# A change to a kernel

A Trainium2 kernel in Tile. Each change is traced through the code before it is run; then its result is given, and at the end why.

## The inputs

From the reference program:

~~~python
kernel_name = 'mk_decoder_preln_d2_seqx_r4_3a4373'
~~~

The reference program's inputs, by name, type and shape:

~~~text
x: float32 [16, 112, 256]
ctx_1024: float32 [16, 375, 256]
L0_attn_Wq: float32 [256, 256]
L0_attn_bq: float32 [256]
L0_attn_Wk: float32 [256, 256]
L0_attn_bk: float32 [256]
L0_attn_Wv: float32 [256, 256]
L0_attn_bv: float32 [256]
L0_attn_Wo: float32 [256, 256]
L0_attn_bo: float32 [256]
L0_xattn_W_Q: float32 [256, 256]
L0_xattn_b_Q: float32 [256]
L0_xattn_W_K: float32 [256, 256]
L0_xattn_b_K: float32 [256]
L0_xattn_W_V: float32 [256, 256]
L0_xattn_b_V: float32 [256]
L0_xattn_W_O: float32 [256, 256]
L0_xattn_b_O: float32 [256]
L0_ffn_gate_w: float32 [256, 16]
L0_ffn_gate_b: float32 [16]
L0_ffn_shared_wg: float32 [256, 128]
L0_ffn_shared_wu: float32 [256, 128]
L0_ffn_shared_wd: float32 [128, 256]
L0_ffn_experts_wg: float32 [16, 256, 128]
L0_ffn_experts_wu: float32 [16, 256, 128]
L0_ffn_experts_wd: float32 [16, 128, 256]
L1_attn_W_qkv: float32 [256, 3072]
L1_attn_W_out: float32 [1024, 256]
L1_xattn_g1: float32 [256]
L1_xattn_b1: float32 [256]
L1_xattn_g2: float32 [256]
L1_xattn_b2: float32 [256]
L1_xattn_Wq: float32 [256, 512]
L1_xattn_Wkv: float32 [256, 1024]
L1_xattn_Wout: float32 [512, 256]
L1_xattn_bout: float32 [256]
L1_ffn_router_w: float32 [256, 8]
L1_ffn_router_b: float32 [8]
L1_ffn_w_c_fc: float32 [8, 256, 1024]
L1_ffn_b_c_fc: float32 [8, 1, 1024]
L1_ffn_w_gate: float32 [8, 256, 1024]
L1_ffn_b_gate: float32 [8, 1, 1024]
L1_ffn_w_c_proj: float32 [8, 1024, 256]
L1_ffn_b_c_proj: float32 [8, 1, 256]
~~~

## The kernel

This version passes the check below. Parts that the changes do not touch are left out, as marked.

~~~python
from contextlib import ExitStack
import numpy as np
import concourse.bass as bass
import concourse.tile as tile
from concourse import mybir
from concourse._compat import with_exitstack
F32 = mybir.dt.float32
U32 = mybir.dt.uint32
AF = mybir.ActivationFunctionType
ALU = mybir.AluOpType
AX = mybir.AxisListType
PSUM = bass.MemoryType.PSUM
DRAM = bass.MemoryType.DRAM
B, L, D = 16, 112, 256
S = 375
KC = 125
NKC = S // KC
# ... lines 18 to 25 left out
EPS_Z = 1e-6
BIG = 1e30
def _constants():
    p = np.arange(128)
    idx = (np.float32(np.pi / 2) * np.arange(1, L + 1, dtype=np.float32) / np.float32(L)).astype(np.float32)
# ... lines 31 to 37 stand in the diff
    )
    rows = lambda r: np.broadcast_to(np.asarray(r, np.float32)[None, :], (128, len(r)))
# ... lines 40 to 47 stand in the diff
        "rev8": rows(E1 - np.arange(E1)),
# ... lines 49 to 55 stand in the diff
                ((p[:, None] + 128 * i) % E0 == np.arange(B * E0)[None, :] % E0)
                & ((p[:, None] + 128 * i) // E0 < np.arange(B * E0)[None, :] // E0)
                for i in range(2)
            ],
            axis=1,
        ),
        "same": p[:, None] % E0 == np.arange(E0)[None, :],
        "full": rows(BLK * np.arange(NT // BLK)),
        "lower": rows((np.arange(E0)[None, :] < np.arange(E0)[:, None]).ravel()),
        "io_blk": rows(np.arange(NB0)),
        "row_id": 2 * p[:, None] + np.concatenate([2 * L * np.arange(B) + k for k in range(2)])[None, :],
# ... lines 67 to 69 left out
    for name, a in parts.items():
        at[name] = (o, a.shape[1])
        out.append(np.asarray(a, np.float32))
        o += a.shape[1]
    return np.ascontiguousarray(np.concatenate(out, axis=1)), at
CONSTS, CONST_AT = _constants()
@with_exitstack
def tile_decoder(ctx: ExitStack, tc: tile.TileContext, t: dict, out: bass.AP):
    nc = tc.nc
    def pool(stack, name, bufs, **kw):
        return stack.enter_context(tc.tile_pool(name=name, bufs=bufs, **kw))
    cp = pool(ctx, "const", 1)
# ... lines 82 to 106 stand in the diff
            mm(o, l, r, start=(i == 0), stop=(i == len(terms) - 1))
    def bcast(ap, n):
        return ap.unsqueeze(len(ap.shape)).to_broadcast(list(ap.shape) + [n])
    def over(ap, n):
# ... lines 111 to 121 stand in the diff
    ident = const("ident")
    ones = const("ones")
    eps = cp.tile([128, 1], F32, tag="eps", name="eps")
    nc.gpsimd.memset(eps, EPS_LN)
    power = cp.tile([128, NKC], F32, tag="power", name="power")
    nc.gpsimd.memset(power, -0.5)
    def rows_of(w):
        return w.rearrange("(c p) n -> p c n", p=128)
    WR = 6144
    w_all = wp.tile([128, 3 * WR], F32, tag="w", name="w_all")
    def load_w(at, parts):
        views, o = [], at
        for w in parts:
            c, k = w.shape[0] // 128, w.shape[1]
            v = w_all[:, o : o + c * k].rearrange("p (c n) -> p c n", c=c)
            nc.sync.dma_start(v, rows_of(w))
# ... lines 138 to 177 stand in the diff
    cr = cp.tile([KC, B * NKC], F32, tag="cr", name="cr")
    cstack = ExitStack()
    cxp = pool(cstack, "cx", 2)
    def load_ctx(b):
        cx = cxp.tile([KC, NKC, D], F32, tag="cx", name="cx")
# ... lines 183 to 233 stand in the diff
    def norm_one(lp, b, keep=None, affine=None, dst=None):
        if keep is None:
            mv = sm.tile([L, 2], F32, tag="nmv", name="nmv", bufs=4)
            r = sm.tile([L, 1], F32, tag="nr", name="nr", bufs=4)
        else:
            mv, r = keep[0][:, b, :], keep[1][:, b : b + 1]
        xn = lp.tile([L, D], F32, tag="xn", name="xn", bufs=2) if dst is None else dst
        stats_of(mv, x[:, b, :])
        rstd_pow(r, mv[:, 1:2])
        normed(xn, x[:, b, :], mv[:, 0:1], r)
        if affine is not None:
            mv2 = sm.tile([L, 2], F32, tag="nmv", name="nmv", bufs=4)
            r2 = sm.tile([L, 1], F32, tag="nr", name="nr", bufs=4)
            stats_of(mv2, xn)
# ... lines 248 to 254 stand in the diff
                nc.vector.tensor_copy(
                    xnT[:, :, b * L : (b + 1) * L], pt[:, : 2 * L].rearrange("p (c l) -> p c l", l=L)
                )
            else:
                for c in range(2):
                    nc.scalar.activation(
                        xnT[:, c, b * L : (b + 1) * L],
                        pt[:, c * L : (c + 1) * L],
                        AF.Identity,
                        bias=vec(affine[1] + c),
                        scale=vec(affine[0] + c),
                    )
        return to_xnT
    def xT(c, b, n=1):
        return xnT[:, c, b * L : (b + n) * L]
    def top_two(lp, v, n, rev):
        nb = v.shape[1]
# ... lines 272 to 275 left out
        for k in range(2):
            m, at, oh = b1(f"m{k}"), b1(f"at{k}"), bn(f"oh{k}")
            eq = bn("eq")
            nc.vector.tensor_reduce(m, cur, AX.X, ALU.max)
# ... lines 280 to 284 left out
            if k == 0:
                cur = bn("rest")
                nc.vector.scalar_tensor_tensor(
# ... lines 288 to 291 left out
                    ALU.mult,
                    ALU.add,
# ... lines 294 to 297 left out
    for c in range(2):
        for i, n in enumerate(("wg", "wu")):
# ... lines 300 to 304 left out
    nc.sync.dma_start(e3[:, :, 512:], t["L0_ffn_experts_wd"].rearrange("e p n -> p e n"))
    w_sh = w_all[:, 2 * WR + 4096 : 2 * WR + 4864]
    for i, n in enumerate(("wg", "wu")):
        nc.sync.dma_start(
            w_sh[:, i * 256 : (i + 1) * 256].rearrange("p (c n) -> p c n", c=2), rows_of(t[f"L0_ffn_shared_{n}"])
        )
    nc.sync.dma_start(w_sh[:, 512:], t["L0_ffn_shared_wd"])
    nc.sync.dma_start(call[:, first:], t["consts"][:, first:])
    RW = D + 2
    f0s = ExitStack()
    f0 = pool(f0s, "f0keep", 1)
    xrow = f0.tile([L, B, RW], F32, tag="xrow", name="xrow")
    lg = f0.tile([L, B, E0], F32, tag="lg", name="lg")
    fill = f0.tile([128, RW], F32, tag="fill", name="fill")
# ... lines 319 to 322 left out
    nc.gpsimd.tensor_copy(fill[:, D : D + 1], const("none_id"))
# ... lines 324 to 326 left out
    def swiglu(sp, pg, pu, n):
        sg = sp.tile([128, n], F32, tag=f"sg{n}", name="sg", bufs=3)
        nc.scalar.activation(sg, pg, AF.Silu)
        nc.vector.tensor_tensor(sg, sg, pu, ALU.mult)
        return sg
    cxs = {b: load_ctx(b) for b in range(2)}
    with ExitStack() as ph:
        lp = pool(ph, "a0", 2)
        l1 = pool(ph, "a0one", 1)
        wq, wk, wv, wo = w_attn0
        attnT = l1.tile([128, 2, L, B], F32, tag="attnT", name="attnT")
# ... lines 338 to 461 stand in the diff
        one16 = const("one16")
        for i in range(2):
            nc.gpsimd.memset(qz[i], 0.0)
            nc.gpsimd.memset(mx[i], 0.0)
            nc.gpsimd.memset(va[i], 0.0)
            nc.gpsimd.memset(va[i][:, :, :, 16:17], 1.0)
            nc.vector.memset(kz[i], 0.0)
            nc.vector.tensor_scalar(
                kz[i].rearrange("p q s -> p (q s)"), kz[i].rearrange("p q s -> p (q s)"), one16, None, ALU.add
            )
        def spread(dst, src):
            for g in range(NQ):
                for i in range(4):
                    p = 64 * (g % 2) + 16 * i
                    nc.sync.dma_start(dst[32 * i : 32 * i + 16, g, :], src[p : p + 16, g // 2, :])
        cTs = {}
        def prep(b, part):
            if part == 0:
                if b + 2 < B:
                    cxs[b + 2] = load_ctx(b + 2)
                cT = lp.tile([128, 2, S], F32, tag="cT", name="cT", bufs=1)
                for c in range(2):
                    pt = bank()
# ... lines 485 to 494 left out
                pq = bank()
# ... lines 496 to 505 left out
            if part == 1:
                cT = cTs[b]
                kn = lp.tile([128, 2, S], F32, tag="kn", name="kn", bufs=1)
                for hf in range(2):
                    pk = bank()
# ... lines 511 to 513 left out
            if part == 2:
                cT = cTs.pop(b)
                for j in range(NKC):
                    pv = bank()
# ... lines 518 to 528 left out
        def scores(b, g):
            ps = [bank() for _ in range(4)]
# ... lines 531 to 560 left out
        def values(b, g, pr):
            po = bank()
# ... lines 563 to 574 left out
        def divide(b):
            oq = oqs.pop(b)
            pt = bank()
# ... lines 578 to 587 left out
        def out_T(b):
            o = os_.pop(b)
            oT = lp.tile([128, 2, L], F32, tag="oT", name="oT")
            pt = bank()
# ... lines 592 to 595 left out
        def out_proj(b, oT):
            po = bank()
# ... lines 598 to 602 left out
        def logits(b):
            pl = bank()
# ... lines 605 to 614 left out
        def shared_down(g, act):
            for j in range(2):
                po = bank()
# ... lines 618 to 623 left out
        with tc.manual_schedule(engines={mybir.EngineType.PE}):
# ... lines 625 to 632 left out
            for n, (b, g) in enumerate(quads):
# ... lines 634 to 639 left out
                if b:
# ... lines 641 to 648 left out
                    if g == 3:
                        out_proj(b - 1, oT.pop(b - 1))
# ... lines 651 to 654 left out
                if behind is not None:
# ... lines 656 to 659 left out
            late.pop(0)()
# ... lines 661 to 669 left out
            late.pop(0)()
            logits(B - 1)
            a3 = shared_up(3)
            shared_down(3, a3)
    w_qkv = load_w(2 * WR, [t["L1_attn_W_qkv"][i] for i in range(3)])
# ... lines 675 to 681 stand in the diff
            nc.scalar.activation(lgf, lgf, AF.Exp, scale=-1.0)
            nc.vector.tensor_scalar(lgf, lgf, 1.0, None, ALU.add)
            nc.vector.reciprocal(lgf, lgf)
            (oh0, v0), (oh1, v1) = top_two(l1, lg, E0, const("rev16", L))
            flat = lambda a: a.rearrange("p b n -> p (b n)")
            both = one([L, B * E0], "both")
            nc.vector.tensor_add(both, flat(oh0), flat(oh1))
            pc = bank()
            for i in range(2):
                mm(pc[:, i * L : (i + 1) * L], both[:, i * 128 : (i + 1) * 128], ones[:L, :L], start=True, stop=True)
            cnt = one([128, 2, L], "cnt")
            nc.vector.tensor_copy(cnt.rearrange("p i l -> p (i l)"), pc[:, : 2 * L])
            pr = bank()
            later = const("later").rearrange("p (i n) -> p i n", i=2)
            mm_sum(
                pr[:L, : B * E0],
                [(const("before", L), both)] + [(cnt[:, i, :], later[:, i, :]) for i in range(2)],
            )
            pn = bank()
            mm_sum(pn[:L, :E0], [(cnt[:, i, :], const("same")) for i in range(2)])
            nt = one([L, E0, NT // BLK], "nt")
            nc.vector.tensor_tensor(
                nt, over(const("full", L), E0), bcast(pn[:L, :E0], NT // BLK), ALU.is_lt
            )
            nb, sb, end = one([L, E0], "nb"), one([L, E0], "sb"), one([L, E0], "end")
# ... lines 707 to 723 left out
            tot = one([L, B], "tot")
# ... lines 725 to 765 left out
            def turn(j):
                pt = bank()
                for c in range(2):
                    nc.tensor.transpose(pt[:, c * BLK : (c + 1) * BLK], xbs[j][:, c * 128 : (c + 1) * 128], ident)
                xTs[j] = lp.tile([128, 2 * BLK], F32, tag="bxT", name="bxT", bufs=3)
                nc.vector.tensor_copy(xTs[j], pt[:, : 2 * BLK])
# ... lines 772 to 780 left out
            def turn_act(j):
                pt = bank()
# ... lines 783 to 785 left out
            def down(j):
                xb = xbs.pop(j)
                po = bank()
# ... lines 789 to 791 left out
                to = lp.tile([BLK, 1], U32, tag="to", name="to", bufs=4)
# ... lines 793 to 798 left out
            for n in range(NB0 + 3):
                if n < NB0:
                    fetch(n + 5)
                    turn(n)
# ... lines 803 to 808 left out
    f0s.close()
    ffn1_units = [(hb, e) for hb in range(2) for e in range(E1)]
    def load_ffn1(n):
        if n < len(ffn1_units):
            e = ffn1_units[n][1]
            w_ffn1[n] = load_w(
                (n + 1) % 2 * WR, [t["L1_ffn_w_c_fc"][e], t["L1_ffn_w_gate"][e], t["L1_ffn_w_c_proj"][e]]
# ... lines 816 to 819 left out
    lg1 = cp.tile([L, B, E1], F32, tag="lg1", name="lg1")
    prob = [cp.tile([L, B], F32, tag=f"prob{k}", name=f"prob{k}") for k in range(2)]
    row = [cp.tile([L, B], U32, tag=f"row{k}", name=f"row{k}") for k in range(2)]
# ... lines 823 to 829 stand in the diff
        bs = slice(4 * q, 4 * q + 4)
        (oh0, v0), (oh1, v1) = top_two(lp, lg1[:, bs, :], E1, const("rev8", L))
        p0, ex = prob[0][:, bs], prob[1][:, bs]
        nc.vector.tensor_sub(ex, v1, v0)
        nc.scalar.activation(ex, ex, AF.Exp)
        nc.vector.tensor_scalar(p0, ex, 1.0, None, ALU.add)
        nc.vector.reciprocal(p0, p0)
# ... lines 837 to 843 stand in the diff
            b1 = lambda name: lp.tile([L, 4], F32, tag=f"rt_{name}", name=name, bufs=1)
            tmp = lp.tile([L, 4, E1], F32, tag="rt_tmp", name="tmp", bufs=1)
            for k in range(2):
                pos, ei, ok, rf = b1(f"pos{k}"), b1(f"ei{k}"), b1(f"ok{k}"), b1(f"rf{k}")
                o3 = (oh0, oh1)[k]
                nc.vector.tensor_tensor(
                    tmp, o3, pc[:L, 4 * k * E1 : 4 * (k + 1) * E1].rearrange("p (b n) -> p b n", n=E1), ALU.mult
                )
                nc.vector.tensor_reduce(pos, tmp, AX.X, ALU.add)
                nc.vector.tensor_tensor(tmp, o3, over(const("io8", L), 4), ALU.mult)
                nc.vector.tensor_reduce(ei, tmp, AX.X, ALU.add)
                nc.vector.tensor_scalar(ok, pos, CAP - 0.5, None, ALU.is_lt)
                nc.vector.tensor_scalar(pos, pos, float(CAP - 1), None, ALU.min)
                nc.vector.scalar_tensor_tensor(rf, ei, float(HS), pos, ALU.mult, ALU.add)
                nc.vector.tensor_tensor(row[k][:, bs], rf, const("base", L)[:, bs], ALU.add)
                nc.vector.scalar_tensor_tensor(pos, ei, float(CAP), pos, ALU.mult, ALU.add)
                nc.vector.scalar_tensor_tensor(pos, pos, 1.0, ok, ALU.add, ALU.mult)
                nc.vector.tensor_scalar(place[k][:, bs], pos, -1.0, None, ALU.add)
        return places
    def dispatch1(lp, b):
        slots = const("slots", L)
        dm = lp.tile([L, E1 * CAP], F32, tag="dm", name="dm", bufs=2)
        d1 = lp.tile([L, E1 * CAP], F32, tag="d1", name="d1", bufs=1)
        nc.vector.tensor_scalar(d1, slots, place[0][:, b : b + 1], None, ALU.is_equal)
        nc.vector.scalar_tensor_tensor(dm, slots, place[1][:, b : b + 1], d1, ALU.is_equal, ALU.add)
# ... lines 869 to 875 stand in the diff
            if c:
                nc.scalar.copy(dst, src)
            else:
                nc.vector.tensor_copy(dst, src)
# ... lines 880 to 886 stand in the diff
        late = []
        def evac(n, dst, src):
            if n % 2:
                nc.scalar.copy(dst, src)
            else:
                nc.vector.tensor_copy(dst, src)
        def project(oT, w, n_c, b, **ln):
            po = bank()
            mm_sum(po[:L, :D], [(oT[:, c, :], w[:, c, :]) for c in range(n_c)])
            nc.vector.tensor_add(x[:, b, :], x[:, b, :], po[:L, :D])
            late.append(norm_one(lp, b, **ln))
        qk1, v1 = {}, {}
        def pieces1(g):
            p, u = g // 2, g % 2
            def qk_piece(i, m0):
                if (i, m0) == (0, 0):
                    qk1[g] = lp.tile([128, 2, 4, 2 * L], F32, tag="qk", name="qk")
                w = w_q if i == 0 else w_k
                pq = bank()
                for m in range(2):
                    c0 = (4 * u + m0 + m) * 128
                    mm_sum(
                        pq[:, m * 2 * L : (m + 1) * 2 * L],
                        [(w[:, c, c0 : c0 + 128], xT(c, 2 * p, 2)) for c in range(2)],
                    )
                src = pq[:, : 4 * L].rearrange("p (m l) -> p m l", m=2)
                dst = qk1[g][:, i, m0 : m0 + 2, :]
# ... lines 914 to 917 left out
            def v_piece(i):
                if i == 0:
                    v1[g] = lp.tile([L, 2, 512], F32, tag="v", name="v")
                pv = bank()
# ... lines 922 to 926 left out
        def scores1(g, i):
            ps = [bank() for _ in range(2)]
# ... lines 929 to 946 left out
        def turned1(pr):
            pT = lp.tile([L, 2, 4, L], F32, tag="pT", name="pT")
            for k in range(2):
                pt = bank()
# ... lines 951 to 955 left out
        def values1(g, i, pT):
# ... lines 957 to 959 left out
            po = bank()
# ... lines 961 to 977 left out
        def c_piece(b, c):
# ... lines 979 to 984 left out
            pt = bank()
# ... lines 986 to 990 left out
        def k_piece(b, m):
            if m == 0:
                kTs[b] = lp.tile([128, 4, S], F32, tag="qk", name="kt")
            pk = bank()
            mm_sum(pk[:, :S], [(wkv[:, c, m * 128 : (m + 1) * 128], cTs[b][:, c, :]) for c in range(2)])
            nc.scalar.copy(kTs[b][:, m, :], pk[:, :S])
        def v_piece(b, j):
            if j == 0:
                vs[b] = lp.tile([KC, NKC, 512], F32, tag="v", name="vt")
            pv = bank()
            mm_sum(pv[:KC, :], [(cTs[b][:, c, j * KC : (j + 1) * KC], wkv[:, c, 512:]) for c in range(2)])
            nc.vector.tensor_copy(vs[b][:, j, :], pv[:KC, :])
        def q_piece(g, m):
            if m == 0:
                qTs[g] = lp.tile([128, 4, 4 * L], F32, tag="qt", name="qt")
            pq = bank()
            mm_sum(pq[:, : 4 * L], [(wq[:, c, m * 128 : (m + 1) * 128], xT(c, 4 * g, 4)) for c in range(2)])
            nc.scalar.mul(qTs[g][:, m, :], pq[:, : 4 * L], 0.125)
        def scores(b, u):
            ps = [bank() for _ in range(4)]
# ... lines 1011 to 1023 left out
            for i in range(4):
                nc.vector.tensor_reduce(top[:, i : i + 1], ps[i][:L, :S], AX.X, ALU.max, negate=True)
                nc.scalar.activation(
# ... lines 1027 to 1029 left out
                    bias=top[:, i : i + 1],
                    scale=1.0,
# ... lines 1032 to 1038 left out
        def turned(pr):
            pT = lp.tile([KC, 12, L], F32, tag="pT", name="pT")
            for q in range(3):
                pt = bank()
# ... lines 1043 to 1050 left out
        def values(b, u, pT):
            if u == 0:
                oT2[b] = lp.tile([128, 4, L], F32, tag="oT", name="oT", bufs=2)
            po = bank()
# ... lines 1055 to 1088 left out
        with tc.manual_schedule(engines={mybir.EngineType.PE}):
# ... lines 1090 to 1092 left out
            with tc.issue_after(got):
                w_o, wkv, wq, wo = load_w(
# ... lines 1095 to 1104 left out
            for n, (g, i) in enumerate(units):
                nxt = scores1(*units[n + 1]) if n + 1 < len(units) else None
                pT = turned1(pr)
# ... lines 1108 to 1136 left out
            for n, (b, u) in enumerate(units):
                pT = turned(pr)
# ... lines 1139 to 1151 left out
                if u == 0 and b:
                    project(oT2.pop(b - 1), wo, 4, b - 1, keep=(mv1, r1))
# ... lines 1154 to 1169 left out
                values(b, u, pT)
        project(oT2.pop(B - 1), wo, 4, B - 1, keep=(mv1, r1))
        load_ffn1(1)
        flush(0)
        after.append(lambda: routed(B - 1))
        while after:
            after.pop(0)()
# ... lines 1177 to 1183 stand in the diff
        NJ = HF // 128
        SC = 88
        def hidden(n, j, hT):
            hb, e = ffn1_units[n]
            wf, wg, _ = w_ffn1[n]
            ps = [bank() for _ in range(2)]
            for p, w in zip(ps, (wf, wg)):
                mm_sum(
# ... lines 1192 to 1198 left out
            nc.scalar.activation(gt, ps[1][:, :HS], AF.Identity, bias=vec(n_v + e * NJ + j), scale=1.0)
            nc.vector.scalar_tensor_tensor(
                hT[:, j, :], ps[0][:, :HS], vec(12 + e * NJ + j), gt, ALU.add, ALU.mult
# ... lines 1202 to 1205 left out
        def outputs(n, hT):
            e = ffn1_units[n][1]
            wo = w_ffn1[n][2]
            oT = lp.tile([128, 2, HS], F32, tag="oT", name="oT")
            for m in range(2):
                po = bank()
# ... lines 1212 to 1214 left out
        def rows_out(n, oT):
            hb, e = ffn1_units[n]
            os_ = lp.tile([SC, 3, D], F32, tag="os", name="os")
            for c0, nc_ in ((0, 2), (2, 1)):
                pt = bank()
# ... lines 1220 to 1230 left out
        def collect(b):
            for k in range(2):
                got = lp.tile([L, D], F32, tag="got", name="got", bufs=4)
                nc.gpsimd.indirect_dma_start(
# ... lines 1235 to 1237 left out
                    in_offset=bass.IndirectOffsetOnAxis(ap=row[k][:, b : b + 1], axis=0),
                )
                nc.vector.scalar_tensor_tensor(
                    x[:, b, :], got, prob[k][:, b : b + 1], x[:, b, :], ALU.mult, ALU.add
# ... lines 1242 to 1244 left out
        for n in range(len(ffn1_units) + 1):
            last = n == len(ffn1_units)
            hT = None if last else lp.tile([128, NJ, HS], F32, tag="hT", name="hT")
            for j in range(1 if last else NJ):
                if not last:
                    hidden(n, j, hT)
                if j == 0 and behind is not None:
# ... lines 1252 to 1257 left out
                if j == 2 and behind is not None:
                    rows_out(behind[0], oT)
                    if n == E1:
                        for b in range(HB):
                            collect(b)
# ... lines 1263 to 1269 stand in the diff
    from concourse.bass_utils import run_bass_kernel_spmd as _run
    laid = {k: np.asarray(v) for k, v in inputs.items()}
    laid["L1_attn_W_qkv"] = laid["L1_attn_W_qkv"].reshape(D, 1024, 3).transpose(2, 0, 1)
    laid["consts"] = CONSTS
    nc = _bacc.Bacc("TRN2", target_bir_lowering=False, num_devices=1)
    arrays, args = {}, {}
    for name, a in laid.items():
        a = np.ascontiguousarray(a)
        arrays[f"in_{name}_dram"] = a
        args[name] = nc.dram_tensor(f"in_{name}_dram", a.shape, mybir.dt.from_np(a.dtype), kind="ExternalInput").ap()
    outs = [
        nc.dram_tensor(f"out_{i}_dram", shape, mybir.dt.from_np(np.dtype(dtype)), kind="ExternalOutput").ap()
        for i, (shape, dtype) in enumerate(_OUTS)
    ]
    with tile.TileContext(nc) as tc:
        tile_decoder(tc, args, *outs)
    r = _run(nc, [arrays], core_ids=[0])
    return r.results[0]["out_0_dram"]
~~~

## The check

Each version is built for the chip and then run in the instruction-level simulator with its race detector on. The run must end, and the outputs must be finite and agree with the reference within bounds. A version can fail by a data race, a semaphore race, a deadlock, NaN or inf, wrong values, a read of memory that it has not written, or a refusal by the build. The simulator fills memory that was never written with NaN and refuses most reads of bytes that still belong to an earlier tile. Tile gives a tile its slot at its first write; tiles of one tag take their slots in the order in which the code first writes them, while other ready work may be reordered; a deadlock over slots is found when the kernel is built. The race detector takes semaphore waits and drains, with what follows from them, as order. Queue order serves between TensorE's matmuls and transposes, except in the row-tile case below; on another engine it does not order a compute instruction's write after an earlier compute instruction's read, whatever the distance. It also counts as data races, when nothing orders them, two engines on one PSUM bank and 32-partition quadrant, reads included; two matmuls from different row tiles of one tiling mode into one bank and quadrant; and two Pool instructions in which different Q7 cores both read or both write the same 16 partitions, the cores being counted from each operand's start partition. A wait on an engine's compute instruction covers its earlier compute instructions. Most reads of SBUF or PSUM bytes last written under another tensor's name are refused, padding included.

## Change 1, to the kernel above

~~~diff
--- before.py
+++ after.py
@@ -31,7 +31,11 @@
     sin, cos = np.sin(idx), np.cos(idx)
     tok = np.zeros((128, 2), np.float32)
     tok[:L, 0], tok[:L, 1] = sin, cos
-    even = (p // 16) % 2 == 0
+    both = 14.0 * (tok[:L].astype(np.float64) @ tok[:L].astype(np.float64).T)
+    comp = np.zeros((128, L))
+    comp[:L] = both
+    total = np.zeros((128, 1))
+    total[:L, 0] = both.sum(axis=0)
     half = np.arange(8)
     block = np.concatenate(
         [p[:, None] // 16 == np.arange(128)[None, :] // 16, p[:, None] // 16 == half[None, :]], axis=1
@@ -40,8 +44,9 @@
     parts = {
         "ident": np.eye(128),
         "tok": tok,
-        "parity": np.stack([even * 0.25, ~even * 0.25], axis=1),
         "block": block,
+        "comp": comp,
+        "total": total,
         "before": p[:, None] < np.arange(L)[None, :],
         "ones": np.ones((128, 128)),
         "rev16": rows(E0 - np.arange(E0)),
@@ -49,7 +54,6 @@
         "io8": rows(np.arange(E1)),
         "slots": rows(np.arange(E1 * CAP)),
         "base": rows(CAP * (np.arange(B) % HB)),
-        "sincos": rows(np.concatenate([sin, cos])),
         "one16": (p[:, None] % 32 == 16),
         "later": np.concatenate(
             [
@@ -82,25 +86,10 @@
     xp = pool(ctx, "x", 1)
     sm = pool(ctx, "small", 3)
     wp = pool(ctx, "w", 1)
-    ps = {}
-    def psum_pools(singles=False):
-        stack = ExitStack()
-        kw = dict(space=PSUM, reuse_waits="tile")
-        if singles:
-            ps["T"] = ps["M"] = pool(stack, "psB", 8, **kw), "B"
-        else:
-            ps["S"] = pool(stack, "psS", 2, **kw), "S"
-            ps["T"] = pool(stack, "psT", 2, **kw), "T"
-            ps["M"] = pool(stack, "psM", 2, **kw), "M"
-        return stack
-    banks = psum_pools()
+    banks = pool(ctx, "ps", 8, space=PSUM, reuse_waits="tile")
     dr = pool(ctx, "dram", 1, space=DRAM)
-    def pair():
-        return ps["S"][0].tile([128, 2, 512], F32, tag=ps["S"][1], name="pS")
-    def bankT():
-        return ps["T"][0].tile([128, 512], F32, tag=ps["T"][1], name="pT")
-    def bankM():
-        return ps["M"][0].tile([128, 512], F32, tag=ps["M"][1], name="pM")
+    def bank():
+        return banks.tile([128, 512], F32, tag="B", name="pT")
     mm = nc.tensor.matmul
     def mm_sum(o, terms):
         for i, (l, r) in enumerate(terms):
@@ -111,11 +100,12 @@
         return ap.unsqueeze(1).to_broadcast([ap.shape[0], n, ap.shape[1]])
     x = xp.tile([L, B, D], F32, tag="x", name="x_res")
     xnT = xp.tile([128, 2, NT], F32, tag="xnT", name="xnT")
-    for g in range(4):
-        nc.sync.dma_start(x[:, 4 * g : 4 * g + 4, :], t["x"][4 * g : 4 * g + 4].rearrange("b l d -> l b d"))
     call = cp.tile([128, CONSTS.shape[1]], F32, tag="call", name="call")
-    first = CONST_AT["later"][0]
-    nc.scalar.dma_start(call[:, :first], t["consts"][:, :first])
+    early, first = CONST_AT["before"][0], CONST_AT["later"][0]
+    nc.scalar.dma_start(call[:, :early], t["consts"][:, :early])
+    def load_x(b, n):
+        nc.sync.dma_start(x[:, b : b + n, :], t["x"][b : b + n].rearrange("b l d -> l b d"))
+    load_x(0, 2)
     def const(name, p=128):
         o, n = CONST_AT[name]
         return call[:p, o : o + n]
@@ -138,40 +128,44 @@
             views.append(v)
             o += c * k
         return views
-    w_attn0 = load_w(2 * WR, [t["L0_attn_Wq"], t["L0_attn_Wk"], t["L0_attn_Wv"], t["L0_attn_Wo"]])
+    w_attn0 = load_w(2 * WR, [t[f"L0_attn_W{n}"] for n in "qkv"])
+    load_x(2, 2)
+    for g in range(1, 4):
+        load_x(4 * g, 4)
+    w_attn0 += load_w(2 * WR + 1536, [t["L0_attn_Wo"]])
     bV = cp.tile([KC, D], F32, tag="bV", name="bV")
-    nc.gpsimd.dma_start(bV, t["L0_xattn_b_V"].partition_broadcast(KC))
+    nc.sync.dma_start(bV, t["L0_xattn_b_V"].partition_broadcast(KC))
     gate_b = cp.tile([L, E0], F32, tag="gate_b", name="gate_b")
-    nc.gpsimd.dma_start(gate_b, t["L0_ffn_gate_b"].partition_broadcast(L))
+    nc.sync.dma_start(gate_b, t["L0_ffn_gate_b"].partition_broadcast(L))
     router_b = cp.tile([L, E1], F32, tag="router_b", name="router_b")
-    nc.gpsimd.dma_start(router_b, t["L1_ffn_router_b"].partition_broadcast(L))
+    nc.sync.dma_start(router_b, t["L1_ffn_router_b"].partition_broadcast(L))
     gate_w = cp.tile([128, 2, E0], F32, tag="gate_w", name="gate_w")
-    nc.gpsimd.dma_start(gate_w, rows_of(t["L0_ffn_gate_w"]))
+    nc.sync.dma_start(gate_w, rows_of(t["L0_ffn_gate_w"]))
     router_w = cp.tile([128, 2, E1], F32, tag="router_w", name="router_w")
-    nc.gpsimd.dma_start(router_w, rows_of(t["L1_ffn_router_w"]))
+    nc.sync.dma_start(router_w, rows_of(t["L1_ffn_router_w"]))
     bo2 = cp.tile([L, 2, D], F32, tag="bo2", name="bo2")
     for i, n in enumerate(("L0_attn_bo", "L0_xattn_b_O")):
-        nc.gpsimd.dma_start(bo2[:, i, :], t[n].partition_broadcast(L))
+        nc.sync.dma_start(bo2[:, i, :], t[n].partition_broadcast(L))
     n_h = E1 * HF // 128
     v_o = 12 + n_h
     n_v = v_o + 2 * E1
-    vs_ = ExitStack()
-    vp = pool(vs_, "vrows", 1)
-    vrow = vp.tile([n_v, 128], F32, tag="vrow", name="vrow")
-    for i, n in enumerate(
-        ("L0_xattn_b_Q", "L0_xattn_b_K", "L1_xattn_g1", "L1_xattn_b1", "L1_xattn_g2", "L1_xattn_b2")
-    ):
-        nc.gpsimd.dma_start(vrow[2 * i : 2 * i + 2, :], t[n].rearrange("(r c) -> r c", c=128))
-    nc.gpsimd.dma_start(vrow[v_o:, :], t["L1_ffn_b_c_proj"].rearrange("e o (r c) -> (e o r) c", c=128))
-    nc.gpsimd.dma_start(vrow[12:v_o, :], t["L1_ffn_b_c_fc"].rearrange("e o (r c) -> (e o r) c", c=128))
-    grow = vp.tile([n_h, 128], F32, tag="grow", name="grow")
-    nc.gpsimd.dma_start(grow, t["L1_ffn_b_gate"].rearrange("e o (r c) -> (e o r) c", c=128))
     vT = cp.tile([128, n_v + n_h], F32, tag="vT", name="vT")
-    pv = bankT()
-    nc.tensor.transpose(pv[:, :n_v], vrow, ident[:n_v, :n_v])
-    nc.tensor.transpose(pv[:, n_v : n_v + n_h], grow, ident[:n_h, :n_h])
-    nc.vector.tensor_copy(vT, pv[:, : n_v + n_h])
-    vs_.close()
+    def load_vectors(vp):
+        vrow = vp.tile([n_v, 128], F32, tag="vrow", name="vrow")
+        for i, n in enumerate(
+            ("L0_xattn_b_Q", "L0_xattn_b_K", "L1_xattn_g1", "L1_xattn_b1", "L1_xattn_g2", "L1_xattn_b2")
+        ):
+            nc.sync.dma_start(vrow[2 * i : 2 * i + 2, :], t[n].rearrange("(r c) -> r c", c=128))
+        nc.sync.dma_start(vrow[v_o:, :], t["L1_ffn_b_c_proj"].rearrange("e o (r c) -> (e o r) c", c=128))
+        nc.sync.dma_start(vrow[12:v_o, :], t["L1_ffn_b_c_fc"].rearrange("e o (r c) -> (e o r) c", c=128))
+        grow = vp.tile([n_h, 128], F32, tag="grow", name="grow")
+        nc.sync.dma_start(grow, t["L1_ffn_b_gate"].rearrange("e o (r c) -> (e o r) c", c=128))
+        def turn():
+            pv = bank()
+            nc.tensor.transpose(pv[:, :n_v], vrow, ident[:n_v, :n_v])
+            nc.tensor.transpose(pv[:, n_v : n_v + n_h], grow, ident[:n_h, :n_h])
+            nc.vector.tensor_copy(vT, pv[:, : n_v + n_h])
+        return turn
     def vec(i):
         return vT[:, i : i + 1]
     cmv = cp.tile([KC, B * NKC, 2], F32, tag="cmv", name="cmv")
@@ -183,51 +177,12 @@
         nc.sync.dma_start(cx, t["ctx_1024"][b].rearrange("(c p) d -> p c d", p=KC))
         return cx
     w_xattn0 = load_w(2 * WR + 2048, [t[f"L0_xattn_W_{n}"] for n in "QKVO"])
-    def rstd_of(mv, shape, tag):
-        r = sm.tile(shape, F32, tag=f"rstd{tag}", name="rstd", bufs=2)
-        nc.scalar.activation(r, mv[:, :, 1], AF.Sqrt, bias=eps[: shape[0]], scale=1.0)
-        nc.vector.reciprocal(r, r)
-        return r
     def stats_of(mv, src):
         st = sm.tile([src.shape[0], 6], F32, tag=f"st{src.shape[0]}", name="st", bufs=4)
         nc.vector.bn_stats(st, src)
         nc.vector.bn_aggr(mv, st)
     def normed(dst, src, mv, r):
         nc.vector.tensor_scalar(dst, src, mv, r, ALU.subtract, ALU.mult)
-    def layernorm(lp, keep=None, also=None, affine=None):
-        mv = sm.tile([L, B, 2], F32, tag="mv", name="mv", bufs=2)
-        for b in range(B):
-            stats_of(mv[:, b, :], x[:, b, :])
-        r = rstd_of(mv, [L, B], "x")
-        for g in range(4):
-            xn = keep[:, 4 * g : 4 * g + 4, :] if keep is not None else lp.tile([L, 4, D], F32, tag="xn", name="xn")
-            for i in range(4):
-                b = 4 * g + i
-                normed(xn[:, i, :], x[:, b, :], mv[:, b, 0:1], r[:, b : b + 1])
-                if also is not None:
-                    also(b, xn[:, i, :])
-            if affine is not None:
-                mv2 = sm.tile([L, 4, 2], F32, tag="mv2", name="mv2", bufs=2)
-                for i in range(4):
-                    stats_of(mv2[:, i, :], xn[:, i, :])
-                r2 = rstd_of(mv2, [L, 4], "2")
-                for i in range(4):
-                    normed(xn[:, i, :], xn[:, i, :], mv2[:, i, 0:1], r2[:, i : i + 1])
-            for c in range(2):
-                pt = bankT()
-                for i in range(4):
-                    nc.tensor.transpose(
-                        pt[:, i * L : (i + 1) * L], xn[:, i, c * 128 : (c + 1) * 128], ident[:L, :L]
-                    )
-                dst = xnT[:, c, g * 4 * L : (g + 1) * 4 * L]
-                if affine is not None:
-                    nc.scalar.activation(
-                        dst, pt[:, : 4 * L], AF.Identity, bias=vec(affine[1] + c), scale=vec(affine[0] + c)
-                    )
-                elif c == 0:
-                    nc.vector.tensor_copy(dst, pt[:, : 4 * L])
-                else:
-                    nc.scalar.copy(dst, pt[:, : 4 * L])
     def rstd_pow(r, var):
         nc.gpsimd.tensor_scalar(r, var, EPS_LN, None, ALU.add)
         nc.gpsimd.tensor_tensor(r, r, power[: r.shape[0], : r.shape[1]], ALU.pow)
@@ -248,7 +203,7 @@
             rstd_pow(r2, mv2[:, 1:2])
             normed(xn, xn, mv2[:, 0:1], r2)
         def to_xnT():
-            pt = bankT()
+            pt = bank()
             for c in range(2):
                 nc.tensor.transpose(pt[:, c * L : (c + 1) * L], xn[:, c * 128 : (c + 1) * 128], ident[:L, :L])
             if affine is None:
@@ -338,124 +293,152 @@
         bqkv = l1.tile([L, 3, D], F32, tag="bqkv", name="bqkv")
         for i, n in enumerate(("bq", "bk", "bv")):
             nc.scalar.dma_start(bqkv[:, i, :], t[f"L0_attn_{n}"].partition_broadcast(L))
-        sin_p, cos_p = const("tok", L)[:, 0:1], const("tok", L)[:, 1:2]
-        sc = const("sincos").rearrange("p (s l) -> p s l", s=2)
-        block = const("block")
-        layernorm(lp)
-        def part1(b):
+        turn_vectors = load_vectors(l1)
+        tok, block = const("tok", L), const("block")
+        heads = lambda a: a.rearrange("p (f h) -> p f h", f=2)
+        qks, vas, tots, qfs, kvs, outs = {}, {}, {}, {}, {}, {}
+        def norm0(b):
+            mv = sm.tile([L, 2], F32, tag="nmv", name="nmv", bufs=4)
+            r = sm.tile([L, 1], F32, tag="nr", name="nr", bufs=4)
+            xn = lp.tile([L, D], F32, tag="xn", name="xn", bufs=3)
+            stats_of(mv, x[:, b, :])
+            rstd_pow(r, mv[:, 1:2])
+            normed(xn, x[:, b, :], mv[:, 0:1], r)
             nc.gpsimd.tensor_add(x[:, b, :], x[:, b, :], bo2[:, 0, :])
-            ps = pair()
-            mm_sum(ps[:L, 0, :D], [(xT(c, b), wq[:, c, :]) for c in range(2)])
-            mm_sum(ps[:L, 0, D:], [(xT(c, b), wk[:, c, :]) for c in range(2)])
-            mm_sum(ps[:L, 1, :D], [(xT(c, b), wv[:, c, :]) for c in range(2)])
+            return xn
+        def norm0_T(b, xn):
+            pt = bank()
+            for c in range(2):
+                nc.tensor.transpose(pt[:, c * L : (c + 1) * L], xn[:, c * 128 : (c + 1) * 128], ident[:L, :L])
+            nc.scalar.copy(xnT[:, :, b * L : (b + 1) * L], pt[:, : 2 * L].rearrange("p (c l) -> p c l", l=L))
+        def project0(b):
+            pqk, pv = bank(), bank()
+            for i, w in enumerate((wq, wk)):
+                mm_sum(pqk[:L, i * D : (i + 1) * D], [(xT(c, b), w[:, c, :]) for c in range(2)])
+            mm_sum(pv[:L, :D], [(xT(c, b), wv[:, c, :]) for c in range(2)])
             qk = lp.tile([L, 32, 16], F32, tag="qk", name="qk", bufs=3)
             qkf = qk.rearrange("p h d -> p (h d)")
-            nc.vector.tensor_tensor(qkf, ps[:L, 0, :], bqkv[:, 0:2, :].rearrange("p i d -> p (i d)"), ALU.add)
-            va = lp.tile([L, 2, 136], F32, tag="va", name="va", bufs=3)
-            nc.vector.tensor_tensor(
-                va[:, :, :128],
-                ps[:L, 1, :D].rearrange("p (h d) -> p h d", h=2),
-                bqkv[:, 2, :].rearrange("p (h d) -> p h d", h=2),
-                ALU.add,
-            )
-            nc.gpsimd.memset(va[:, :, 128:], 1.0)
+            nc.vector.tensor_tensor(qkf, pqk[:L, :], bqkv[:, 0:2, :].rearrange("p i d -> p (i d)"), ALU.add)
             top = sm.tile([L, 32], F32, tag="a0top", name="top")
             nc.vector.tensor_reduce(top, qk, AX.X, ALU.max)
+            va = lp.tile([L, D], F32, tag="va", name="va", bufs=4)
+            nc.vector.tensor_tensor(va, pv[:L, :D], bqkv[:, 2, :], ALU.add)
             nc.gpsimd.tensor_tensor(qk, qk, bcast(top, 16), ALU.subtract)
             nc.scalar.activation(qkf, qkf, AF.Exp)
-            tot = sm.tile([L, 32], F32, tag="a0tot", name="tot")
-            nc.vector.tensor_reduce(tot, qk, AX.X, ALU.add)
-            nc.vector.reciprocal(tot, tot)
-            nc.gpsimd.tensor_tensor(qk, qk, bcast(tot, 16), ALU.mult)
-            return qk, va
-        def part2(b, qk, va):
+            qks[b], vas[b] = qk, va
+        def features(b):
+            qk, va = qks.pop(b), vas[b]
             q = qk[:, :16, :].rearrange("p h d -> p (h d)")
             k = qk[:, 16:, :].rearrange("p h d -> p (h d)")
-            kf = lp.tile([L, 4, D], F32, tag="kf", name="kf")
-            ck = lp.tile([L, D], F32, tag="ck", name="ck")
-            nc.vector.tensor_scalar(ck, k, -1.0, 1.0, ALU.mult, ALU.add)
-            for i, src in enumerate((k, ck)):
-                nc.vector.tensor_scalar(kf[:, 2 * i, :], src, sin_p, None, ALU.mult)
-                nc.vector.tensor_scalar(kf[:, 2 * i + 1, :], src, cos_p, None, ALU.mult)
-            pq = bankT()
-            for hf in range(2):
-                nc.tensor.transpose(pq[:, hf * L : (hf + 1) * L], q[:, hf * 128 : (hf + 1) * 128], ident[:L, :L])
-            pq3 = pq[:, : 2 * L].rearrange("p (h l) -> p h l", l=L)
-            qf = lp.tile([128, 2, 4, L], F32, tag="qf", name="qf")
-            cq = lp.tile([128, 2, L], F32, tag="cq", name="cq")
-            nc.scalar.activation(cq, pq3, AF.Copy, bias=1.0, scale=-1.0)
+            qs = lp.tile([L, 2, D], F32, tag="qs", name="qs")
             for s in range(2):
-                nc.vector.tensor_tensor(qf[:, :, s, :], pq3, over(sc[:, s, :], 2), ALU.mult)
-                nc.gpsimd.tensor_tensor(qf[:, :, 2 + s, :], cq, over(sc[:, s, :], 2), ALU.mult)
-            kv = lp.tile([128, 2, 4, 136], F32, tag="kv", name="kv")
-            for hf in range(2):
-                pk = pair()
-                for i in range(4):
-                    o = (i % 2) * 136
-                    mm(
-                        pk[:, i // 2, o : o + 136],
-                        kf[:, i, hf * 128 : (hf + 1) * 128],
-                        va[:, hf, :],
-                        start=True,
-                        stop=True,
-                    )
-                for br in range(2):
-                    nc.vector.tensor_tensor(
-                        kv[:, hf, 2 * br : 2 * br + 2, :],
-                        pk[:, br, :272].rearrange("p (s n) -> p s n", s=2),
-                        over(block, 2),
-                        ALU.mult,
-                    )
-            return qf, kv
-        def part3(b, qf, kv):
-            po = pair()
-            for br in range(2):
-                for hf in range(2):
-                    mm_sum(
-                        po[:L, br, hf * 136 : (hf + 1) * 136],
-                        [(qf[:, hf, 2 * br + s, :], kv[:, hf, 2 * br + s, :]) for s in range(2)],
-                    )
-            o4 = po[:L, :, :272].rearrange("p r (h n) -> p r h n", n=136)
-            z = sm.tile([L, 2, 2, 8], F32, tag="z", name="z")
-            nc.vector.tensor_scalar(z, o4[:, :, :, 128:], EPS_Z, None, ALU.max)
+                nc.scalar.activation(qs[:, s, :], q, AF.Copy, scale=tok[:, s : s + 1])
+            pq = bank()
+            for f in range(2):
+                for s in range(2):
+                    o = (2 * f + s) * L
+                    nc.tensor.transpose(pq[:, o : o + L], qs[:, s, f * 128 : (f + 1) * 128], ident[:L, :L])
+            qf = lp.tile([128, 4, L], F32, tag="qf", name="qf")
+            nc.scalar.copy(qf.rearrange("p n l -> p (n l)"), pq[:, : 4 * L])
+            tot = sm.tile([L, 32], F32, tag="a0tot", name="tot", bufs=4)
+            nc.vector.tensor_reduce(tot, qk, AX.X, ALU.add)
+            rk = sm.tile([L, 16], F32, tag="a0rk", name="rk", bufs=2)
+            nc.vector.reciprocal(rk, tot[:, 16:])
+            rs = sm.tile([L, 2, 16], F32, tag="a0rs", name="rs", bufs=2)
+            nc.vector.tensor_tensor(rs, bcast(tok, 16), over(rk, 2), ALU.mult)
+            v2 = lp.tile([L, 2, 2, 136], F32, tag="v2", name="v2")
+            nc.gpsimd.tensor_copy(v2[:, :, :, 128:], rs.rearrange("p s (f h) -> p f s h", f=2))
+            for s, e in enumerate((nc.vector, nc.gpsimd)):
+                e.tensor_tensor(
+                    v2[:, :, s, :128].rearrange("p f (h m) -> p f h m", m=16),
+                    va.rearrange("p (f h m) -> p f h m", f=2, m=16),
+                    bcast(heads(rs[:, s, :]), 16),
+                    ALU.mult,
+                )
+            kv = lp.tile([128, 2, 2, 136], F32, tag="kv", name="kv")
+            for f in range(2):
+                pk = bank()
+                mm(
+                    pk[:, :272],
+                    k[:, f * 128 : (f + 1) * 128],
+                    v2[:, f].rearrange("p s n -> p (s n)"),
+                    start=True,
+                    stop=True,
+                )
+                nc.vector.tensor_tensor(
+                    kv[:, f], pk[:, :272].rearrange("p (s n) -> p s n", s=2), over(block, 2), ALU.mult
+                )
+            tots[b], qfs[b], kvs[b] = tot, qf, kv
+        def branches(b):
+            qf, kv, tot, va = qfs.pop(b), kvs.pop(b), tots.pop(b), vas.pop(b)
+            po, pc = bank(), bank()
+            for f in range(2):
+                mm_sum(po[:L, f * 136 : (f + 1) * 136], [(qf[:, 2 * f + s, :], kv[:, f, s, :]) for s in range(2)])
+            mm(pc[:L, :D], const("comp", L), va, start=True, stop=True)
+            o3 = po[:L, :272].rearrange("p (f n) -> p f n", n=136)
+            z = sm.tile([L, 2, 16], F32, tag="z", name="z")
+            zs = [heads(z[:, i, :]) for i in range(2)]
+            sq, zt = heads(tot[:, :16]), o3[:, :, 128:]
+            nc.vector.scalar_tensor_tensor(zs[0], sq, EPS_Z, zt, ALU.mult, ALU.max)
+            nc.vector.scalar_tensor_tensor(zs[1], sq, const("total", L), zt, ALU.mult, ALU.add)
+            nc.vector.scalar_tensor_tensor(zs[1], sq, EPS_Z, zs[1], ALU.mult, ALU.max)
             nc.vector.reciprocal(z, z)
+            sh = sm.tile([L, 2, 16], F32, tag="sh", name="sh")
+            nc.vector.tensor_add(sh[:, 0, :], z[:, 0, :], z[:, 1, :])
+            nc.vector.tensor_mul(sh[:, 1, :], tot[:, :16], z[:, 1, :])
             a = lp.tile([L, 2, D], F32, tag="a", name="a")
-            for br in range(2):
-                nc.vector.tensor_tensor(
-                    a[:, br, :].rearrange("p (h g m) -> p h g m", h=2, m=16),
-                    o4[:, br, :, :128].rearrange("p h (g m) -> p h g m", m=16),
-                    bcast(z[:, br], 16),
-                    ALU.mult,
-                )
+            nc.vector.tensor_tensor(
+                a[:, 0, :].rearrange("p (f h m) -> p f h m", f=2, m=16),
+                o3[:, :, :128].rearrange("p f (h m) -> p f h m", m=16),
+                bcast(heads(sh[:, 0, :]), 16),
+                ALU.mult,
+            )
+            nc.vector.tensor_tensor(
+                a[:, 1, :].rearrange("p (h m) -> p h m", m=16),
+                pc[:L, :D].rearrange("p (h m) -> p h m", m=16),
+                bcast(sh[:, 1, :], 16),
+                ALU.mult,
+            )
             nc.gpsimd.tensor_add(a[:, 0, :], a[:, 0, :], a[:, 1, :])
-            pt = bankT()
+            outs[b] = a
+        def out_T0(b):
+            a = outs.pop(b)
+            pt = bank()
             for c in range(2):
                 nc.tensor.transpose(pt[:, c * L : (c + 1) * L], a[:, 0, c * 128 : (c + 1) * 128], ident[:L, :L])
             nc.scalar.copy(attnT[:, :, :, b], pt[:, : 2 * L].rearrange("p (c l) -> p c l", l=L))
-        one, two = {}, {}
-        for i in range(B + 2):
-            if i < B:
-                one[i] = part1(i)
-            if 0 <= i - 1 < B:
-                two[i - 1] = part2(i - 1, *one.pop(i - 1))
-            if 0 <= i - 2:
-                part3(i - 2, *two.pop(i - 2))
-        n_l = L // B
-        for b in range(B):
-            po = bankM()
-            terms = [
-                (attnT[:, c, n_l * b : n_l * (b + 1), :].rearrange("p l b -> p (l b)"), wo[:, c, :]) for c in range(2)
-            ]
-            mm_sum(po[:L, :D], terms)
-            nc.vector.tensor_add(x[:, b, :], x[:, b, :], po[:L, :D])
-    banks.close()
-    banks = psum_pools(singles=True)
+        with tc.manual_schedule(engines={mybir.EngineType.PE}):
+            xns = {b: norm0(b) for b in range(2)}
+            norm0_T(0, xns.pop(0))
+            for i in range(B + 3):
+                if i < B:
+                    project0(i)
+                if i + 2 < B:
+                    xns[i + 2] = norm0(i + 2)
+                if i + 1 < B:
+                    norm0_T(i + 1, xns.pop(i + 1))
+                if 0 <= i - 3:
+                    out_T0(i - 3)
+                if 0 <= i - 1 < B:
+                    features(i - 1)
+                if 0 <= i - 2 < B:
+                    branches(i - 2)
+                if i == 8:
+                    turn_vectors()
+            n_l = L // B
+            for b in range(B):
+                po = bank()
+                terms = [
+                    (attnT[:, c, n_l * b : n_l * (b + 1), :].rearrange("p l b -> p (l b)"), wo[:, c, :])
+                    for c in range(2)
+                ]
+                mm_sum(po[:L, :D], terms)
+                nc.vector.tensor_add(x[:, b, :], x[:, b, :], po[:L, :D])
     with ExitStack() as ph:
         lp = pool(ph, "x0", 2)
         l1 = pool(ph, "x0one", 1)
         wq, wk, wv, wo = w_xattn0
         NQ = 4
-        bank = bankT
         twice = lambda shape, name: [l1.tile(shape, F32, tag=f"{name}{i}", name=f"{name}{i}") for i in range(2)]
         kz, qz = twice([128, NQ, S], "kz"), twice([128, NQ, L], "qz")
         va, mx = twice([KC, NKC, 16, 32], "va"), twice([L, NQ, 4, 32], "mx")
@@ -675,7 +658,6 @@
     with ExitStack() as ph:
         lp = pool(ph, "f0", 2)
         l1 = pool(ph, "f0one", 1)
-        bank = bankT
         one = lambda shape, name: l1.tile(shape, F32, tag=name, name=name)
         with tc.manual_schedule(engines={mybir.EngineType.PE}):
             lgf = lg.rearrange("p b n -> p (b n)")
@@ -823,7 +805,7 @@
     place = [cp.tile([L, B], F32, tag=f"place{k}", name=f"place{k}") for k in range(2)]
     einT = [w_all[:, 2 * WR : 2 * WR + 2 * E1 * HS].rearrange("p (c e n) -> p c e n", c=2, e=E1)]
     def logits1(b):
-        pl = bankT()
+        pl = bank()
         mm_sum(pl[:L, :E1], [(xT(c, b), router_w[:, c, :]) for c in range(2)])
         nc.vector.tensor_tensor(lg1[:, b, :], pl[:L, :E1], router_b, ALU.add)
     def route1(lp, q):
@@ -837,7 +819,7 @@
         nc.vector.tensor_mul(ex, ex, p0)
         oh = [o.rearrange("p b n -> p (b n)") for o in (oh0, oh1)]
         def places():
-            pc = bankT()
+            pc = bank()
             before = const("before", L)
             mm_sum(pc[:L, : 4 * E1], [(before, oh[0])])
             mm_sum(pc[:L, 4 * E1 : 8 * E1], [(before, oh[1]), (ones[:L, :L], oh[0])])
@@ -869,7 +851,7 @@
         xn = lp.tile([L, D], F32, tag="xn", name="xn", bufs=2)
         normed(xn, x[:, b, :], mv1[:, b, 0:1], r1[:, b : b + 1])
         for c in range(2):
-            pe = bankT()
+            pe = bank()
             mm(pe[:, : E1 * CAP], xn[:, c * 128 : (c + 1) * 128], dm, start=True, stop=True)
             dst = einT[b // HB][:, c, :, b % HB * CAP : (b % HB + 1) * CAP]
             src = pe[:, : E1 * CAP].rearrange("p (e s) -> p e s", s=CAP)
@@ -880,7 +862,6 @@
     with ExitStack() as ph:
         lp = pool(ph, "a1", 2)
         w_q, w_k, w_v = w_qkv
-        bank = bankT
         bout = lp.tile([L, D], F32, tag="bout", name="bout", bufs=1)
         nc.gpsimd.dma_start(bout, t["L1_xattn_bout"].partition_broadcast(L))
         rows = lambda k: slice(64 * k, 64 * k + 64)
@@ -1177,7 +1158,6 @@
     cstack.close()
     with ExitStack() as ph:
         lp = pool(ph, "f1", 2)
-        bank = bankT
         e1T = lp.tile([128, 2, E1, HS], F32, tag="e1T", name="e1T", bufs=1)
         einT.append(e1T)
         eo = [dr.tile([E1 * HS, D], F32, tag=f"eo{hb}", name=f"eo{hb}") for hb in range(2)]
@@ -1263,7 +1243,6 @@
             behind = (n, hT)
         for b in range(HB, B):
             collect(b)
-    banks.close()
 _OUTS = [((B, L, D), "float32")]
 def kernel(**inputs):
     import concourse.bacc as _bacc
~~~

### Trace

1. Hunks in order.
- `_constants`: drops `even`, `parity` and `sincos`; adds `comp` (128 x 112) and `total` (128 x 1) before "before".
- Pools: the S/T/M PSUM pools become one `banks` pool, tag "B", 8 slots, with `bank()`.
- Loads: `x` goes through `load_x`; `call` gets `early` and `first`, with one scalar DMA of `call[:, :early]`.
- Weights and biases: `Wo` is loaded apart; biases move from gpsimd to sync; `vrow` and `grow` move to `load_vectors`, with the transposes in `turn()`.
- Layernorm: `rstd_of` and `layernorm` go.
- Phase a0 is rewritten: `norm0`, `norm0_T`, `project0`, `features`, `branches`, `out_T0`, under a manual PE schedule.
- Later hunks rename `bankT` to `bank` and drop the pool closing.

2. Algebra of the new constants. The old second branch used `ck` = 1 - k and `cq` = 1 - q. Over 16 softmaxed features, the sum of (1-q)(1-k) is 16 - 1 - 1 + q.k = 14 + q.k. The position factor is sin.sin + cos.cos, which is `tok @ tok.T`. So `comp` = 14 tok tok^T supplies the constant term, and `total` is its row sum, the matrix being symmetric. The q stays unnormalised by `tot[:, :16]` (sq), so the numerator is `po + sq*pc` and the denominator `zt + sq*total`, with `EPS_Z` scaled by sq in both `max` lines. The line `a[:, 0]` = po*(z0+z1) and `a[:, 1]` = pc*sq*z1 agree with that. The k normalisation enters through `rk` in `rs`, both in the values and in the 8 count columns. The algebra holds.

3. PSUM shapes. `pqk[:L, i*D:(i+1)*D]` fills 512 columns, one 2 KiB bank. `pq` uses 4*112 = 448 columns, `pk` 272, `po` 272. `pv` in `turn` is the old transpose moved. Groups inside one bank run one after the other on PE, so a later `start=True` clears bits only after the earlier group has ended; the Trainium skill's PSUM page states that bits, not data, are cleared. Does a pair of engines share a bank? Each `bank()` is its own tile, and readers of it get waits from its data dependences. Closed.

4. Legality. GpSimd takes `qk`, `top`, `v2`, `va`, `rs`, `a`, `x`, `bo2`: all SBUF. `scalar_tensor_tensor(zs[0], sq, EPS_Z, zt, ...)` has one PSUM tensor, `zt`. The three transposing copies are ScalarE with fp32 to SBUF. No operand offends.

5. Slots in a0. At trip 0, `project0(0)` writes `qk`, `va`; at trip 1 `features(0)` takes `qk[0]` after `project0(1)`; at trip 2 `branches(0)` frees `va[0]` after `project0(2)`. So `va` has three live of 4 and `qk` two of 3. At trip 8, `out_T0(5)`, `features(7)`, `branches(6)` and `turn_vectors()` run. The last trip, 18, does only `out_T0(15)`. `xn` has at most two or three live of 3: at trip i, `norm0(i+2)` is traced while `xns[i+1]` is live. `outs[b]` lives one trip of the 2 slots of `a`. At most two banks are held at once by one helper, of 8. No slot cycle shows.

6. Constants: which bytes of `call` are written? The removed line was `nc.scalar.dma_start(call[:, :first], t["consts"][:, :first])` with `first = CONST_AT["later"][0]`. The added line writes `call[:, :early]`, with `early = CONST_AT["before"][0]`. The unchanged line writes `call[:, first:]`. Does something write `call[:, early:first]`? The name `early` is born in this hunk and appears only on its definition and on the first DMA. The following hunks add `load_x(2, 2)`, the loop over g, `Wo`, the biases, `bqkv` and `load_vectors`; none names `call` or `t["consts"]` as a destination or source. Unchanged lines cannot name `early`, and they had no cause to load a range that the old `:first` load already covered.

7. Which constants lie in the gap? In `parts` order: ident, tok, block, comp, total, then before, ones, rev16, rev8, io8, slots, base, one16, then later. `ident` (128), `tok` (2), `block` (136), `comp` (112) and `total` (1) end at column 379, so `early` = 379. The gap begins there with `before` (112) and `ones` (128) and runs through `one16`. Those columns of `call` have no writer.

8. Who reads them? In a0: `ident`, `tok`, `block`, `comp`, `total`, all below 379, so that phase runs clean. In x0: `one16 = const("one16")` feeds `nc.vector.tensor_scalar(kz[i]..., one16, None, ALU.add)`, a [128, 1] pointer scalar out of the gap, on both trips i = 0 and 1. Later: `ones[:L, :L]` as a matmul operand, `const("before", L)`, `rev16`, `rev8`, `io8`, `slots`, `base`. Could Tile's tracking supply a writer? Tile orders accesses; it writes no data. The bytes under `call` in the gap keep their initial fill, which is NaN in the simulator, and `kz` would carry it into every score. This happens on every schedule.

9. Remaining places. The bias and gate loads on `nc.sync` are plain fp32 copies, legal there. `vT` is written by `turn()` at trip 8 and first used through `vec` in later phases, ordered by its tile. `load_x` covers batches 0-1, 2-3, then 4-15. The SBUF total cannot be formed from the printed lines; the wide `kf` tile goes, and the added `comp` takes under 0.5 KiB.

10. Weighing. Steps 2 to 5 and 9 leave the new attention branch sound. Step 6 leaves columns `early:first` of `call` without a writer, and the first printed read, `one16` in the `kz` add, meets it with certainty. NaN would follow from it, but the first event is the read of memory never written. The forecast is a failure on that read.

Verdict before the run: it reads memory that it has not written, or goes out of bounds (chance of passing: 3 in 100).

### Result

The version read memory that it had not written, or went out of bounds.

~~~text
RuntimeError: Attempt to read data for sbuf tensor call_74 (id: 8) accessed memory that's uninitialized
~~~

## Trying a fix

Steps 6 to 8 found it: the message's `call_74` is the tile `call`, whose columns `early:first`, from 379 up to "later", lost their only writer. The repair must load that range; placing it after `Wo` keeps the change's early loads first.

~~~diff
--- before.py
+++ after.py
@@ -134,4 +134,5 @@
         load_x(4 * g, 4)
     w_attn0 += load_w(2 * WR + 1536, [t["L0_attn_Wo"]])
+    nc.sync.dma_start(call[:, early:first], t["consts"][:, early:first])
     bV = cp.tile([KC, D], F32, tag="bV", name="bV")
     nc.sync.dma_start(bV, t["L0_xattn_b_V"].partition_broadcast(KC))
~~~

The three loads of `call` now meet at `early` and `first`, so every constant has a writer, and Tile makes each reader wait for it. The added DMA takes no new tile and overlaps no other range of `call`. The remaining risk is a fault in the rewritten attention or in later phases that the refused read hid, such as a race or wrong values; the trace's algebra and slot counts make that unlikely. Chance of passing: 90 in 100.

The patched version passed the check.

The run confirms that the kernel passes the check once the gap is loaded; the patched version was not run on a chip. The added DMA writes the missing bytes and Tile orders their readers behind it, so it cures the fault. It gives up nothing of the change: the load of a0's constants and the loads of `x` still stand before it in the code, at the cost of one more DMA on `nc.sync`. That no left-out line fills the gap was taken from the trace.

## Why change 1 failed

The rule comes from the message: a read of bytes that nothing wrote can be refused. Before the change the two loads of the constant table met at `first`, so each column had a writer; with the first load cut at `early`, that no longer held. The reader that stopped the run is likely `one16`, though the message names no instruction.

A chip would be harmed too (not run): no instruction in the printed code fills those columns, so `one16`, `before`, `ones` and the router constants would be leftover SBUF contents.

The trace in hindsight. Step 6 decided it by asking who writes `call[:, early:first]`, and step 7's recount holds: 128 + 2 + 136 + 112 + 1 = 379. Step 8's pick of `one16` fits the message, which does not name the reader; the NaN that it foresaw in `kz` was not reached, the read itself being refused.

Step 6 rested partly on a guess that left-out lines do not load the gap; the refused read and the pass with one added load bear it out. Step 6 slips in listing `bqkv` among what the hunks add: its load is an unchanged context line. It does not touch `call`, so the finding stands. Step 5's limit of two banks held by one helper is short: `features` takes three, `pq` and two `pk`, and no printed line makes the matmuls into `pk` wait for the copy out of `pq`. Three of 8 slots still close no cycle.

The patched version leaves the new attention lines of a0 as they are and passes, which settles the doubts closed in steps 2 to 5 for the check, not for a chip.

To carry over. When a load of a packed tile is shortened or split, check that every column that is read still has a writer: look for a place where the remaining loads no longer meet, and list what falls in the gap and who reads it.
